# A change to a kernel

A Trainium2 kernel in Tile. Each change is traced through the code before it is run; then its result is given, and at the end why.

## The inputs

The reference program's inputs, by name, type and shape:

~~~text
x: float32 [3327, 512]
adj: int32 [3327, 3327]
L0_gnn_W: float32 [512, 512]
L0_gnn_a: float32 [128]
L0_gnn_gamma: float32 [512]
L0_gnn_beta: float32 [512]
L1_gnn_W_self: float32 [512, 512]
L1_gnn_b_self: float32 [512]
L1_gnn_W_nb: float32 [512, 512]
L1_gnn_b_nb: float32 [512]
L1_gnn_W_comb: float32 [1024, 512]
L1_gnn_b_comb: float32 [512]
L2_gnn_W: float32 [8, 512, 64]
L2_gnn_a1: float32 [8, 64]
L2_gnn_a2: float32 [8, 64]
L3_gnn_W: float32 [8, 512, 64]
L3_gnn_a: float32 [8, 128]
~~~

## The kernel

This version passes the check below. Parts that the changes do not touch are left out, as marked.

~~~python
from contextlib import ExitStack
from itertools import zip_longest
import concourse.bass as bass
import concourse.tile as tile
from concourse import mybir
from concourse.masks import make_identity
from concourse._compat import with_exitstack
F32 = mybir.dt.float32
BF16 = mybir.dt.bfloat16
I32 = mybir.dt.int32
I8 = mybir.dt.int8
U8 = mybir.dt.uint8
U16 = mybir.dt.uint16
AF = mybir.ActivationFunctionType
ALU = mybir.AluOpType
ET = mybir.EngineType
AX = mybir.AxisListType
PSUM = bass.MemoryType.PSUM
DRAM = bass.MemoryType.DRAM
P = 128
H = 8
F = 64
D = H * F
KC = D // P
BANK = 512
ALPHA = 0.2
EPS = 1e-5
OFF = -128.0
NONE = -1.0e30
NQ = 4
RANGE = 7
GB = 64
CAPS = (22, 15, 13, 12, 11, 10, 9, 9, 9) + 4 * (8,) + 6 * (7,) + 11 * (6,) + 21 * (5,) + (4,)
HALF = 64
BATCH = 4
WB = 16
LNB = 5
ROW = H * (F + 1) + H
UNIT = 3
SUNIT = 2
SROWS = 8
SAHEAD = 2
SMALL = 53.0
SHIFT = 20.0
GATS = (("L0_gnn_W", "L0_a_i", "L0_a_j"), ("L2_gnn_W", "L2_gnn_a1", "L2_gnn_a2"), ("L3_gnn_W", "L3_a_i", "L3_a_j"))
@with_exitstack
def general(ctx: ExitStack, tc: tile.TileContext, t: dict, out: bass.AP):
    nc = tc.nc
    N = out.shape[0]
    NP = t["x"].shape[0]
    NB = NP // P
    QW = NP // NQ
    def used(c):
        return min(P, N - c * P)
    n_ranges = -(-NB // RANGE)
    ranges, at = [], 0
# ... lines 57 to 60 left out
    dram = ctx.enter_context(tc.tile_pool(name="dram", bufs=1, space=DRAM))
    const = ctx.enter_context(tc.tile_pool(name="const", bufs=1))
    x1 = dram.tile([NP, D], F32, name="x1")
    x2 = dram.tile([NP, D], F32, name="x2")
    x3 = dram.tile([NP, D], F32, name="x3")
    bias_dram = dram.tile([NP, NP], BF16, name="bias_dram")
    recip_dram = dram.tile([1, NP], F32, name="recip_dram")
    ident = const.tile([P, P], F32, name="ident")
    make_identity(nc, ident)
    ones = const.tile([P, P], F32, name="ones")
    nc.vector.memset(ones, 1.0)
    ones_bf = const.tile([P, P], BF16, name="ones_bf")
    nc.vector.memset(ones_bf, 1.0)
    eps_t = const.tile([P, 1], F32, name="eps_t")
    nc.vector.memset(eps_t, EPS)
    maskT = const.tile([P, NB, NP], I8, name="maskT")
    with tc.tile_pool(name="setup", bufs=2) as sp, tc.tile_pool(name="setup1", bufs=1) as s1, tc.tile_pool(
        name="deg_ps", bufs=1, space=PSUM
    ) as dps:
        nbk = -(-NP // BANK)
        deg_ps = dps.tile([P, nbk, BANK], F32, name="deg_ps")
        for c in range(NB):
            a = sp.tile([P, NP], I32, name="adjT_i", tag="adjT_i")
            nc.sync.dma_start(a, t["adjT"][c * P : (c + 1) * P, :])
            m = sp.tile([P, NP], BF16, name="mask_bf", tag="mask_bf")
# ... lines 86 to 92 left out
        deg = s1.tile([P, NP], F32, name="deg")
# ... lines 94 to 96 left out
        alone = s1.tile([P, NP], BF16, name="alone")
# ... lines 98 to 100 left out
        rec = s1.tile([1, NP], F32, name="rec")
# ... lines 102 to 106 left out
    def normed(pool, xin, c):
        xt = pool.tile([P, D], F32, name="ln_x", tag="ln_x", bufs=3)
        nc.sync.dma_start(xt, xin[c * P : (c + 1) * P, :])
        st = pool.tile([P, nc.vector.BN_STATS_DIM], F32, name="ln_st", tag="ln_st", bufs=3)
        nc.vector.bn_stats(st, xt)
        mv = pool.tile([P, nc.vector.BN_AGGR_DIM], F32, name="ln_mv", tag="ln_mv", bufs=3)
        nc.vector.bn_aggr(mv, st)
        rs = pool.tile([P, 1], F32, name="ln_rs", tag="ln_rs", bufs=3)
        nc.scalar.activation(rs, mv[:, 1:2], AF.Sqrt, bias=eps_t)
        nc.vector.reciprocal(rs, rs)
        nc.vector.tensor_scalar(xt, xt, mv[:, 0:1], rs, ALU.subtract, ALU.mult)
        return xt
    def gat(layer, xin, W, a_i, a_j, finish):
        with ExitStack() as lx:
            keep = lx.enter_context(tc.tile_pool(name=f"keep{layer}", bufs=1))
            ldram = lx.enter_context(tc.tile_pool(name=f"ldram{layer}", bufs=1, space=DRAM))
            d_dram = ldram.tile([H, NP], F32, name=f"d_dram{layer}")
            uv_dram = ldram.tile([2 * H, NP], F32, name=f"uv_dram{layer}")
            V = keep.tile([P, NB, H, F + 1], F32, name=f"V{layer}")
            nc.gpsimd.memset(V[:, :, :, F : F + 1], 1.0)
            sd = keep.tile([P, 2 * H, NB], F32, name=f"sd{layer}")
            d02 = keep.tile([P, H, NB], F32, name=f"d02{layer}")
            uv = keep.tile([P, 2 * H, NB], F32, name=f"uv{layer}")
            def to_rows(pool, psum, src, k, dst):
                flat = src.rearrange("p r c -> p (r c)")
                rows = dst.rearrange("r (c p) -> (r c) p", p=P)
                for s in range(0, k * NB, P):
                    n = min(P, k * NB - s)
                    ps = psum.tile([P, BANK], F32, name="tr_ps", tag="tr_ps")
                    nc.tensor.transpose(ps[:n, :P], flat[:, s : s + n], ident)
                    sb = pool.tile([P, P], F32, name="tr_sb", tag="tr_sb", bufs=2)
                    nc.vector.tensor_copy(sb[:n, :], ps[:n, :P])
                    nc.sync.dma_start(rows[s : s + n, :], sb[:n, :])
            with tc.tile_pool(name=f"proj{layer}", bufs=1) as pp, tc.tile_pool(
                name=f"proj_ps{layer}", bufs=2, space=PSUM
            ) as pps:
                Wt = pp.tile([P, KC, D], F32, name="Wt")
                nc.sync.dma_start(Wt, W.rearrange("(kc p) o -> p kc o", p=P))
                WA = pp.tile([P, KC, 2 * H], F32, name="WA")
                for k, a in enumerate((a_i, a_j)):
                    ab = pp.tile([P, D], F32, name="a_bc", tag="a_bc", bufs=2)
                    nc.sync.dma_start(ab, a.partition_broadcast(P))
                    for kc in range(KC):
                        pr = pp.tile([P, D], F32, name="wa_pr", tag="wa_pr", bufs=2)
# ... lines 151 to 154 left out
                for c in range(NB):
                    xt = normed(pp, xin, c)
                    tp = pps.tile([P, KC, P], F32, name="h_ps", tag="h_ps")
                    for kc in range(KC):
                        nc.tensor.transpose(tp[:, kc, :], xt[:, kc * P : (kc + 1) * P], ident)
                    hT = pp.tile([P, KC, P], F32, name="hT", tag="hT", bufs=2)
                    nc.scalar.activation(hT, tp, AF.Relu)
                    wh = pps.tile([P, D], F32, name="wh_ps", tag="wh_ps")
                    sp_ = pps.tile([P, BANK], F32, name="sd_ps", tag="sd_ps")
# ... lines 164 to 173 left out
            with tc.tile_pool(name=f"mx{layer}", bufs=2) as mp, tc.tile_pool(
                name=f"mx_ps{layer}", bufs=2, space=PSUM
            ) as mps:
                part = mp.tile([P, H, NB, NQ], F32, name="part", tag="part", bufs=1)
                for q in range(NQ):
                    q0 = q * QW
                    rows = []
                    for h in range(H):
                        dr = mp.tile([P, QW], F32, name="d_row", tag="d_row", bufs=H + 2)
                        nc.sync.dma_start(dr, d_dram[h, q0 : q0 + QW].partition_broadcast(P))
                        rows.append(dr)
                    for c in range(NB):
                        mb = mp.tile([P, QW], BF16, name="mb", tag="mb", bufs=3)
                        if layer == 0:
                            a = mp.tile([P, QW], I32, name="adj_i", tag="adj_i", bufs=2)
# ... lines 189 to 193 left out
                        for h in range(H):
                            junk = mp.tile([P, QW], BF16, name="junk", tag="junk", bufs=2)
# ... lines 196 to 198 left out
                m = mp.tile([P, H, NB], F32, name="m", tag="m", bufs=1)
# ... lines 200 to 206 left out
            with tc.tile_pool(name=f"att{layer}", bufs=2) as ap, tc.tile_pool(
                name=f"acc_ps{layer}", bufs=2, space=PSUM
            ) as aps, tc.tile_pool(name=f"ot_ps{layer}", bufs=2, space=PSUM) as ops:
                for r0, nb in ranges:
# ... lines 211 to 213 left out
                    hp = ap.tile([P, RANGE, D], F32, name="hp", tag="hp", bufs=1)
                    for h in range(H):
                        ur = ap.tile([P, RANGE * P], F32, name="u_row", tag="u_row")
                        nc.sync.dma_start(ur[:, :w], uv_dram[h, i0 : i0 + w].partition_broadcast(P))
                        vr = ap.tile([P, RANGE * P], F32, name="v_row", tag="v_row")
                        nc.sync.dma_start(vr[:, :w], uv_dram[H + h, i0 : i0 + w].partition_broadcast(P))
                        acc = aps.tile([P, 2, BANK], F32, name="acc", tag="acc")
                        for c in range(NB):
                            e = ap.tile([P, RANGE * P], F32, name="e", tag="e", bufs=3)
# ... lines 223 to 227 left out
                            pe = ap.tile([P, RANGE * P], F32, name="pe", tag="pe", bufs=2)
# ... lines 229 to 238 left out
                        oT = ap.tile([F + 1, RANGE * P], F32, name="oT", tag="oT", bufs=1)
                        for b in range(ns):
                            nc.scalar.copy(oT[:, b * sw : (b + 1) * sw], acc[: F + 1, b, :sw])
                        tp = ops.tile([P, RANGE, F + 1], F32, name="ot_ps", tag="ot_ps")
# ... lines 243 to 246 left out
                        rd = ap.tile([P, RANGE, 1], F32, name="rd", tag="rd")
# ... lines 248 to 255 left out
    def elu_into(xin, dst):
        def finish(r0, nb, hp, pool):
            for b in range(nb):
                c = r0 + b
                k = used(c) if dst is out else P
                xr = pool.tile([P, D], F32, name="fin_x", tag="fin_x")
                nc.sync.dma_start(xr, xin[c * P : (c + 1) * P, :])
                ng = pool.tile([P, D], F32, name="fin_e", tag="fin_e")
# ... lines 264 to 270 left out
    hp_dram = dram.tile([NP, D], F32, name="hp_dram")
    def spill(r0, nb, hp, pool):
        nc.sync.dma_start(
            hp_dram[r0 * P : (r0 + nb) * P, :].rearrange("(b p) o -> p b o", p=P), hp[:, :nb, :]
        )
    gat(0, t["x"], t["L0_gnn_W"], t["L0_a_i"], t["L0_a_j"], spill)
    with tc.tile_pool(name="bn", bufs=1) as bp, tc.tile_pool(name="bn_ps", bufs=1, space=PSUM) as bps:
        y = bp.tile([P, NB, D], F32, name="bn_y")
        for c in range(NB):
            nc.sync.dma_start(y[:, c, :], hp_dram[c * P : (c + 1) * P, :])
        gam = bp.tile([P, D], F32, name="gam")
        nc.sync.dma_start(gam, t["L0_gnn_gamma"].partition_broadcast(P))
        bet = bp.tile([P, D], F32, name="bet")
        nc.sync.dma_start(bet, t["L0_gnn_beta"].partition_broadcast(P))
        mean_ps = bps.tile([P, D], F32, name="mean_ps")
# ... lines 286 to 288 left out
        mean = bp.tile([P, D], F32, name="bn_mean")
        nc.vector.tensor_scalar_mul(mean, mean_ps, 1.0 / N)
        var_ps = bps.tile([P, D], F32, name="var_ps")
        for c in range(NB):
            k = used(c)
            nc.vector.tensor_tensor(y[:, c, :], y[:, c, :], mean, ALU.subtract)
            sq = bp.tile([P, D], F32, name="bn_sq", tag="bn_sq", bufs=2)
            nc.scalar.activation(sq, y[:, c, :], AF.Square)
            nc.tensor.matmul(var_ps, ones[:k, :], sq[:k, :], start=(c == 0), stop=(c == NB - 1))
        sc = bp.tile([P, D], F32, name="bn_sc")
        nc.scalar.activation(sc, var_ps, AF.Sqrt, bias=eps_t, scale=1.0 / N)
        nc.vector.reciprocal(sc, sc)
        nc.vector.tensor_tensor(sc, sc, gam, ALU.mult)
        for c in range(NB):
            xr = bp.tile([P, D], F32, name="bn_x", tag="bn_x", bufs=3)
# ... lines 304 to 308 left out
    G = 2
    GW = G * P
    JH = 2
    with ExitStack() as sx:
        hh_pool = sx.enter_context(tc.tile_pool(name="sage_h", bufs=1))
        hh = hh_pool.tile([P, NB, D], F32, name="sage_h")
        with tc.tile_pool(name="sage_ln", bufs=1) as lp:
# ... lines 316 to 318 left out
        gp = sx.enter_context(tc.tile_pool(name="sage", bufs=1))
        ags = sx.enter_context(tc.tile_pool(name="sage_agg", bufs=1, space=PSUM))
        gps = sx.enter_context(tc.tile_pool(name="sage_ps", bufs=2, space=PSUM))
        Ws = gp.tile([P, KC, D], F32, name="Ws")
        nc.sync.dma_start(Ws, t["L1_gnn_W_self"].rearrange("(kc p) o -> p kc o", p=P))
        Wn = gp.tile([P, KC, D], F32, name="Wn")
        nc.sync.dma_start(Wn, t["L1_gnn_W_nb"].rearrange("(kc p) o -> p kc o", p=P))
        Wc = gp.tile([P, 2 * KC, D], F32, name="Wc")
        nc.sync.dma_start(Wc, t["L1_gnn_W_comb"].rearrange("(kc p) o -> p kc o", p=P))
        bsn = gp.tile([P, 2, KC], F32, name="bsn")
# ... lines 329 to 331 left out
        bc = gp.tile([P, D], F32, name="bc")
        nc.sync.dma_start(bc, t["L1_gnn_b_comb"].partition_broadcast(P))
        for g0 in range(0, NB, G):
            nb = min(G, NB - g0)
            i0, w = g0 * P, nb * P
            agg = ags.tile([P, KC, BANK], F32, name="agg", tag="agg")
            for j0 in range(0, NB, JH):
                nj = min(JH, NB - j0)
                mf = gp.tile([P, JH, GW], F32, name="mf", tag="mf", bufs=2)
# ... lines 341 to 354 left out
            rr = gp.tile([P, GW], F32, name="rr", tag="rr", bufs=2)
            nc.sync.dma_start(rr[:, :w], recip_dram[0, i0 : i0 + w].partition_broadcast(P))
            aggT = gp.tile([P, KC, GW], F32, name="aggT", tag="aggT")
            for kc in range(KC):
                nc.vector.tensor_tensor(aggT[:, kc, :w], agg[:, kc, :w], rr[:, :w], ALU.mult)
            hT = gp.tile([P, KC, GW], F32, name="sage_hT", tag="sage_hT")
            for b in range(nb):
                tp = gps.tile([P, KC, P], F32, name="sage_tp", tag="sage_tp")
# ... lines 363 to 365 left out
            comb = gp.tile([P, 2, KC, GW], F32, name="comb", tag="comb")
            for k, (Wx, src) in enumerate(((Ws, hT), (Wn, aggT))):
                for fc in range(KC):
                    ps = gps.tile([P, BANK], F32, name="sage_f", tag="sage_tp")
# ... lines 370 to 378 left out
            for b in range(nb):
                c = g0 + b
                xr = gp.tile([P, D], F32, name="sage_x", tag="sage_x", bufs=2)
                nc.sync.dma_start(xr, x1[c * P : (c + 1) * P, :])
                ps = gps.tile([P, D], F32, name="sage_o", tag="sage_o")
# ... lines 384 to 392 left out
                o = gp.tile([P, D], F32, name="sage_out", tag="sage_out", bufs=1)
# ... lines 394 to 398 left out
def products(ctx, tc, t):
    nc = tc.nc
    pool = ctx.enter_context(tc.tile_pool(name="wa", bufs=1))
    WA = pool.tile([P, 3, KC, 2 * H], F32, name="WA")
    ok = pool.tile([1, 1], I32, name="ok")
    with tc.tile_pool(name="wa1", bufs=1) as wp, tc.tile_pool(name="wa_ps", bufs=1, space=PSUM) as wps:
        ones = wp.tile([P, P], F32, name="wa_ones")
        nc.vector.memset(ones, 1.0)
        sq = wp.tile([P, 3, KC, 2, H], F32, name="wa_sq")
        for l, (wn, ai, aj) in enumerate(GATS):
            Wt = wp.tile([P, KC, D], F32, name="wa_w", tag="wa_w", bufs=2)
            nc.sync.dma_start(Wt, t[wn].rearrange("(kc p) o -> p kc o", p=P))
            for k, an in enumerate((ai, aj)):
                ab = wp.tile([P, D], F32, name="wa_bc", tag="wa_bc", bufs=2)
                nc.sync.dma_start(ab, t[an].partition_broadcast(P))
                for kc in range(KC):
                    pr = wp.tile([P, D], F32, name="wa_pr", tag="wa_pr", bufs=2)
# ... lines 416 to 424 left out
        ps = wps.tile([P, 3, 2 * H], F32, name="wa_n")
# ... lines 426 to 434 left out
        m = wp.tile([1, 1], F32, name="wa_m")
# ... lines 436 to 439 left out
    def __init__(self, NP):
        self.G = NP // GB
        assert len(CAPS) == self.G
        self.first, self.n = [], 0
        for cap in CAPS:
            self.first.append(self.n)
            self.n += cap
        self.runs = []
        for g, cap in enumerate(CAPS):
            if self.runs and self.runs[-1][2] == cap:
                self.runs[-1][1] += 1
            else:
                self.runs.append([g, 1, cap])
    def batches(self, g, most):
        cap = CAPS[g]
        n = -(-cap // most)
        at = self.first[g]
        for b in range(n):
            w = cap // n + (b < cap % n)
            yield at, w
            at += w
def constants(ctx, tc, N):
    nc = tc.nc
    const = ctx.enter_context(tc.tile_pool(name="fconst", bufs=1))
    c = {}
    c["ident"] = ident = const.tile([P, P], F32, name="fident")
    make_identity(nc, ident)
    c["ones"] = ones = const.tile([P, P], F32, name="fones")
    nc.vector.memset(ones, 1.0)
    c["eps"] = eps_t = const.tile([P, 1], F32, name="feps")
    nc.vector.memset(eps_t, EPS)
    c["down"] = down = const.tile([P, 1], F32, name="fdown")
    nc.vector.memset(down, -SHIFT)
    c["less"] = less = const.tile([P, 1], F32, name="fless")
    nc.vector.memset(less, -1.0)
    c["real"] = real = const.tile([P, 1], F32, name="freal")
    nc.gpsimd.iota(real, pattern=[[0, 1]], base=0, channel_multiplier=1, allow_small_or_imprecise_dtypes=True)
    nc.vector.tensor_scalar(real, real, float((N - 1) % P), None, ALU.is_le)
    c["pow"] = pw = const.tile([P, WB], F32, name="fpow")
    pi = const.tile([P, WB], I32, name="fpow_i")
# ... lines 480 to 484 left out
    c["bit"] = bit = const.tile([P, WB], U16, name="fbit")
# ... lines 486 to 488 left out
class Projection:
    last, pb = "wh_ps", 1
    def __init__(self, tc, cs, N, wl, xin, W, WA, table, r_dram, pool, psum, hb=2):
        self.__dict__.update(locals())
        nc = tc.nc
        self.Wt = pool.tile([P, KC, D], F32, name="fWt")
        nc.sync.dma_start(self.Wt, W.rearrange("(kc p) o -> p kc o", p=P))
        self.NB = xin.shape[0] // P
        self.hs = pool.tile([P, self.NB, KC], F32, name="hs")
        self.norms = Norms(tc, cs, pool, psum, xin, hb)
    def block(self, c):
        nc, pp, pps, WA, wl = self.tc.nc, self.pool, self.psum, self.WA, self.wl
        hT = self.norms.block(c, self.hs)
        wh = pps.tile([P, D], F32, name="wh_ps", tag="wh_ps", bufs=1)
        sd = pps.tile([P, BANK], F32, name="sd_ps", tag="sd_ps", bufs=1)
        for kc in range(KC):
            nc.tensor.matmul(sd[:, :H], hT[:, kc, :], WA[:, wl, kc, H:], start=(kc == 0), stop=(kc == KC - 1))
        for kc in range(KC):
            nc.tensor.matmul(sd[:H, P : 2 * P], WA[:, wl, kc, :H], hT[:, kc, :], start=(kc == 0), stop=(kc == KC - 1))
        for kc in range(KC):
            nc.tensor.matmul(wh, hT[:, kc, :], self.Wt[:, kc, :], start=(kc == 0), stop=(kc == KC - 1))
        row = pp.tile([P, ROW], F32, name="v_row", tag="v_row", bufs=3)
        V = row[:, : H * (F + 1)].rearrange("p (h f) -> p h f", f=F + 1)
        nc.scalar.activation(V[:, :, F : F + 1], sd[:, :H].rearrange("p (h o) -> p h o", o=1), AF.Exp)
        nc.scalar.activation(row[:, H * (F + 1) :], sd[:, :H], AF.Exp, scale=-0.8, bias=self.cs["down"])
        rr = pp.tile([H, P], F32, name="r_row", tag="r_row", bufs=2)
        nc.vector.tensor_scalar(rr, sd[:H, P : 2 * P], -SMALL, SMALL, ALU.max, ALU.min)
        nc.scalar.activation(rr, rr, AF.Exp, scale=0.8, bias=self.cs["down"][:H])
        n = P // GB
        nc.sync.dma_start(
            self.r_dram[c * n : (c + 1) * n, :, :].rearrange("g h i -> h g i"), rr.rearrange("h (g i) -> h g i", i=GB)
# ... lines 520 to 523 left out
    def end(self):
        nc, pp = self.tc.nc, self.pool
        hm = pp.tile([P, KC], F32, name="hm")
        nc.vector.tensor_reduce(hm, self.hs.rearrange("p c k -> p k c"), AX.X, ALU.add)
        mp = self.psum.tile([P, D], F32, name="mean_ps", tag=self.last, bufs=self.pb)
        for kc in range(KC):
            nc.tensor.matmul(mp[0:1, :], hm[:, kc : kc + 1], self.Wt[:, kc, :], start=(kc == 0), stop=(kc == KC - 1))
        mean = pp.tile([1, D], F32, name="mean")
# ... lines 532 to 536 left out
def rsqrt(nc, pool, cs, v, scale=1.0, bufs=3):
    n = v.shape[1]
    y = pool.tile([P, n], F32, name="rs_y", tag=f"rs_y{n}", bufs=bufs)
    g = pool.tile([P, n], F32, name="rs_g", tag=f"rs_g{n}", bufs=bufs)
    nc.scalar.activation(g, v, AF.Ln, scale=scale, bias=cs["eps"])
    nc.scalar.activation(y, g, AF.Exp, scale=-0.5)
    def step():
        h = pool.tile([P, n], F32, name="rs_h", tag=f"rs_h{n}", bufs=bufs)
        nc.vector.tensor_scalar(h, v, -0.5 * scale, -0.5 * EPS, ALU.mult, ALU.add)
        if n == 1:
            nc.vector.tensor_scalar(g, y, y, h, ALU.mult, ALU.mult)
        else:
            nc.vector.tensor_tensor(g, y, y, ALU.mult)
            nc.vector.tensor_tensor(g, g, h, ALU.mult)
        nc.vector.scalar_tensor_tensor(y, g, 1.5, y, ALU.add, ALU.mult)
        return y
    return step
class Following:
    def __init__(self, tc, cs, N, wl, W, WA, table, r_dram, pool, psum, pb=1):
        self.__dict__.update(locals())
        nc = tc.nc
        self.NB = table.shape[0] // P
        self.Wt = pool.tile([P, KC, D], F32, name=f"fWt{wl}")
        nc.sync.dma_start(self.Wt, W.rearrange("(kc p) o -> p kc o", p=P))
        self.hs = pool.tile([P, self.NB, KC], F32, name=f"hs{wl}")
        self.early, self.ready = [], []
    def begin(self, c, xt):
        self.early.append(self.norm(c, xt))
    def tick(self):
        if self.ready and next(self.ready[0], None) is None:
            self.ready.pop(0)
        for g in list(self.early):
            hx = next(g)
            if hx is not None:
                self.early.remove(g)
                self.ready.append(self.rest(*hx))
    def drain(self):
        while self.early or self.ready:
            self.tick()
        self.end()
    last = "p_ps"
    end = Projection.end
    def norm(self, c, xt):
        nc, pp, cs = self.tc.nc, self.pool, self.cs
        junk = pp.tile([P, D], F32, name="ln_j", tag="ln_j", bufs=1)
        st = pp.tile([P, 4], F32, name="ln_s", tag="ln_s", bufs=3)
        nc.scalar.activation(junk, xt, AF.Identity, accum_out=st[:, 0:1])
        nc.scalar.mul(st[:, 1:2], st[:, 0:1], -1.0 / D)
        nc.scalar.activation(junk, xt, AF.Square, bias=st[:, 1:2], accum_out=st[:, 2:3])
        step = rsqrt(nc, pp, cs, st[:, 2:3], 1.0 / D)
        yield
        y = step()
        if c == self.NB - 1:
            nc.vector.tensor_tensor(y, y, cs["real"], ALU.mult)
        yield
        hx = pp.tile([P, D], F32, name="ln_h", tag="ln_h", bufs=3)
        nc.scalar.mul(st[:, 3:4], st[:, 1:2], y)
        nc.scalar.activation(hx, xt, AF.Identity, scale=y, bias=st[:, 3:4])
        yield c, hx
    def rest(self, c, hx):
        nc, pp, WA, wl = self.tc.nc, self.pool, self.WA, self.wl
        tp = self.psum.tile([P, KC, P], F32, name="p_ps", tag="p_ps", bufs=self.pb)
        for kc in range(KC):
            nc.tensor.transpose(tp[:, kc, :], hx[:, kc * P : (kc + 1) * P], self.cs["ident"])
        hT = pp.tile([P, KC, P], F32, name="hT", tag="hT", bufs=2)
        for kc in range(KC):
            nc.scalar.activation(hT[:, kc, :], tp[:, kc, :], AF.Relu, accum_out=self.hs[:, c, kc : kc + 1])
        yield True
        sd = self.psum.tile([P, BANK], F32, name="p_sd", tag="p_ps", bufs=self.pb)
        for kc in range(KC):
            nc.tensor.matmul(sd[:, :H], hT[:, kc, :], WA[:, wl, kc, H:], start=(kc == 0), stop=(kc == KC - 1))
        for kc in range(KC):
            nc.tensor.matmul(sd[:H, P : 2 * P], WA[:, wl, kc, :H], hT[:, kc, :], start=(kc == 0), stop=(kc == KC - 1))
        row = pp.tile([P, ROW], F32, name="v_row", tag="v_row", bufs=2)
        V = row[:, : H * (F + 1)].rearrange("p (h f) -> p h f", f=F + 1)
        nc.scalar.activation(V[:, :, F : F + 1], sd[:, :H].rearrange("p (h o) -> p h o", o=1), AF.Exp)
        nc.scalar.activation(row[:, H * (F + 1) :], sd[:, :H], AF.Exp, scale=-0.8, bias=self.cs["down"])
        rr = pp.tile([H, P], F32, name="r_row", tag="r_row", bufs=2)
        nc.scalar.copy(rr, sd[:H, P : 2 * P])
        yield True
        nc.vector.tensor_scalar(rr, rr, -SMALL, SMALL, ALU.max, ALU.min)
        wh = self.psum.tile([P, D], F32, name="p_wh", tag="p_ps", bufs=self.pb)
        for kc in range(KC):
            nc.tensor.matmul(wh, hT[:, kc, :], self.Wt[:, kc, :], start=(kc == 0), stop=(kc == KC - 1))
        yield True
        nc.scalar.activation(rr, rr, AF.Exp, scale=0.8, bias=self.cs["down"][:H])
        n = P // GB
        nc.sync.dma_start(
            self.r_dram[c * n : (c + 1) * n, :, :].rearrange("g h i -> h g i"), rr.rearrange("h (g i) -> h g i", i=GB)
        )
# ... lines 627 to 629 left out
        yield None
class Norms:
    def __init__(self, tc, cs, pool, psum, xin, hb):
        self.__dict__.update(locals())
        self.NB = xin.shape[0] // P
        self.have = {}
    def prepare(self, c0):
# ... lines 637 to 639 left out
        mv = pool.tile([P, LNB, nc.vector.BN_AGGR_DIM], F32, name="ln_mv", tag="ln_mv", bufs=2)
        ng = pool.tile([P, LNB, 1], F32, name="ln_ng", tag="ln_ng", bufs=2)
        for k in range(n):
            c = c0 + k
            xt = pool.tile([P, D], F32, name="ln_x", tag="ln_x", bufs=LNB + 3)
            nc.sync.dma_start(xt, self.xin[c * P : (c + 1) * P, :])
            st = pool.tile([P, nc.vector.BN_STATS_DIM], F32, name="ln_st", tag="ln_st", bufs=3)
# ... lines 647 to 655 left out
    def block(self, c, hs):
# ... lines 657 to 659 left out
        xt, rs, ng = self.have.pop(c)
        nc.scalar.activation(xt, xt, AF.Identity, scale=rs, bias=ng)
        tp = self.psum.tile([P, KC, P], F32, name="h_ps", tag="h_ps", bufs=self.hb)
        for kc in range(KC):
            nc.tensor.transpose(tp[:, kc, :], xt[:, kc * P : (kc + 1) * P], self.cs["ident"])
        hT = pool.tile([P, KC, P], F32, name="hT", tag="hT", bufs=2)
        for kc in range(KC):
# ... lines 667 to 669 left out
def lists(ctx, tc, t, ls, cs, N, ok, table, proj, idx, rdeg):
    nc = tc.nc
    NP = t["adj"].shape[0]
    NB = NP // P
    G, NCH = ls.G, ls.n
# ... lines 675 to 677 left out
    KH = W2 // P
    NT = -(-NCH // P)
    NW = P // WB
    PG = P // GB
    ident = cs["ident"]
    dram = ctx.enter_context(tc.tile_pool(name="lists_dram", bufs=1, space=DRAM))
    la = dram.tile([NT * P, P], F32, name="list_a")
    lb = dram.tile([NT * P, P], F32, name="list_b")
    with tc.tile_pool(name="lset", bufs=1) as lp:
        rev = lp.tile([P, P], F32, name="rev")
        ri = lp.tile([P, P], I32, name="rev_i")
        nc.gpsimd.iota(ri, pattern=[[1, P]], base=1 - P, channel_multiplier=1)
        nc.vector.tensor_scalar(rev, ri, 0.0, None, ALU.is_equal)
        mir = lp.tile([P, NT * P], F32, name="mir")
# ... lines 692 to 701 left out
        wi = lp.tile([P, NW], I32, name="wsel_i")
        wsel = lp.tile([P, NW], BF16, name="wsel")
        pw = lp.tile([P, 1], F32, name="wsel_p")
        nc.vector.tensor_reduce(pw, cs["pow"], AX.X, ALU.add)
        nc.gpsimd.iota(wi, pattern=[[-WB, NW]], base=0, channel_multiplier=1)
        lo = lp.tile([P, NW], F32, name="wsel_lo")
        hi = lp.tile([P, NW], F32, name="wsel_hi")
# ... lines 709 to 712 left out
        pos = lp.tile([rows, W2], F32, name="pos")
        nc.gpsimd.iota(pos, pattern=[[1 << bits, W2]], base=1 << bits, channel_multiplier=0, allow_small_or_imprecise_dtypes=True)
        one = lp.tile([rows, W2], F32, name="one")
        nc.gpsimd.memset(one, 1.0)
        half = lp.tile([rows, 1], F32, name="half")
        nc.vector.memset(half, 0.0)
        nc.vector.memset(half[HALF:, :], 1.0)
        none = lp.tile([rows, W2], F32, name="none")
        at = lp.tile([rows, W2], I32, name="at")
        with tc.tile_pool(name="lset0", bufs=1) as ap:
            act = ap.tile([P, NB, G], F32, name="act")
            words = ap.tile([P, NB, NB, NW], U16, name="words")
            with tc.tile_pool(name="lset_ps", bufs=2, space=PSUM) as lps:
                for c in range(NB):
                    a = ap.tile([P, NP], I32, name="adj_i", tag="adj_i", bufs=3)
                    nc.sync.dma_start(a, t["adj"][c * P : (c + 1) * P, :])
                    m = ap.tile([P, NP], BF16, name="adj_b", tag="adj_b", bufs=2)
                    nc.vector.tensor_scalar(m, a, 0.0, None, ALU.is_gt)
                    junk = ap.tile([P, NP], BF16, name="adj_s", tag="adj_s", bufs=1)
                    nc.scalar.activation(junk, m, AF.Copy, accum_out=rdeg[:, c : c + 1])
                    nc.vector.tensor_scalar(m[:, N : N + 1], rdeg[:, c : c + 1], 0.0, None, ALU.is_equal)
                    ps = lps.tile([P, NB, NW], F32, name="words_ps", tag="words_ps")
# ... lines 735 to 752 left out
            with tc.tile_pool(name="cnt_ps", bufs=1, space=PSUM) as lps:
                cnt = lps.tile([rows, KH * P], F32, name="cnt")
# ... lines 755 to 763 left out
        shift = lp.tile([rows, W2], F32, name="shift")
        nc.vector.tensor_tensor_scan(shift, one, none, 0.0, ALU.mult, ALU.add)
        had = lp.tile([rows, 1], F32, name="had")
# ... lines 767 to 769 left out
        bit = lp.tile([rows, W2], I32, name="bit")
        mov = lp.tile([rows, W2], I32, name="mov")
# ... lines 772 to 782 left out
        zero = lp.tile([P, P], F32, name="zero")
        nc.gpsimd.memset(zero, 0.0)
        ra = lp.tile([P, NT, P], F32, name="rows_a")
        rb = lp.tile([P, NT, P], F32, name="rows_b")
# ... lines 787 to 801 left out
        with tc.tile_pool(name="lset2_ps", bufs=2, space=PSUM) as lps:
            slots = lp.tile([P, NT * P], F32, name="slots")
            per = lp.tile([P, NT, NT * P], F32, name="perm")
            for q in range(NT):
                nc.vector.tensor_scalar(per[:, q, :], mir, float(q * P), None, ALU.is_equal)
            tb = lp.tile([P, NT * P], F32, name="tb")
            assert NT * P <= BANK
            pa = lps.tile([P, BANK], F32, name="pa", tag="pa")
# ... lines 810 to 812 left out
            pb = lps.tile([P, BANK], F32, name="pb", tag="pb")
# ... lines 814 to 818 left out
            nv = lp.tile([P, NCH], F32, name="nv")
# ... lines 820 to 822 left out
            hp_ = lps.tile([1, rows], F32, name="had_ps", tag="pa")
            nc.tensor.matmul(hp_, had, ident[:rows, :rows], start=True, stop=True)
            hr = lp.tile([1, rows], F32, name="had_row")
            nc.vector.tensor_copy(hr, hp_)
            nc.vector.tensor_tensor(hr[:, :G], hr[:, :G], hr[:, HALF:], ALU.add)
            capr = lp.tile([1, G], F32, name="cap_row")
# ... lines 829 to 831 left out
            over = lp.tile([1, 1], F32, name="over")
            nc.vector.tensor_reduce(over, hr[:, :G], AX.X, ALU.max)
            fit = lp.tile([1, 1], I32, name="fit")
# ... lines 835 to 837 left out
def sparse(ctx: ExitStack, tc: tile.TileContext, t: dict, out: bass.AP, WA, ls, cs, idx, rdeg, first):
    nc = tc.nc
    N = out.shape[0]
    NP = t["x"].shape[0]
    NB = NP // P
    NCH = ls.n
    PG = P // GB
    def used(c):
        return min(P, N - c * P)
    dram = ctx.enter_context(tc.tile_pool(name="fdram", bufs=1, space=DRAM))
    x1 = dram.tile([NP, D], F32, name="fx1")
    x2 = dram.tile([NP, D], F32, name="fx2")
    x3 = dram.tile([NP, D], F32, name="fx3")
    keep = ctx.enter_context(tc.tile_pool(name="fkeep", bufs=1))
    ones = cs["ones"]
    eps_t = cs["eps"]
    mask = keep.tile([P, NCH, GB], U8, name="mask")
    def gather(dst, src, k):
        nc.gpsimd.indirect_dma_start(
            out=dst, out_offset=None, in_=src[:, :], in_offset=bass.IndirectOffsetOnAxis(ap=idx[:, k : k + 1], axis=0)
        )
    def attend(layer, table, r_dram, finish, tick=lambda: None, home=None):
# ... lines 860 to 866 left out
        with tc.tile_pool(name=f"fatt{layer}", bufs=2) as ap, tc.tile_pool(
            name=f"facc_ps{layer}", bufs=2, space=PSUM
        ) as aps, tc.manual_schedule(engines={ET.PE, ET.DVE, ET.Activation}):
            rows, rrs, rbs, accs, ends = {}, {}, {}, {}, []
            def fetch(g):
                if g < ls.G:
                    rr = ap.tile([1, H * GB], F32, name="r_one", tag="r_one", bufs=3)
                    nc.sync.dma_start(rr, r_dram[g : g + 1, :, :].rearrange("g h i -> g (h i)"))
                    rrs[g] = rr
            def spread(g):
                if g < ls.G:
                    rb = aps.tile([P, H * GB], F32, name="r_bc", tag="r_bc", bufs=2)
                    nc.tensor.matmul(rb, ones[0:1, :], rrs.pop(g), start=True, stop=True)
                    rbs[g] = rb.rearrange("p (h i) -> p h i", i=GB)
            def ending(g, hps={}):
                b, u = divmod(g, PG)
                if u == 0:
                    hps[b] = home[:, b, :] if home is not None else None
                    if home is None:
                        hp_ = ap.tile([P, D], F32, name="fhp", tag="hp", bufs=3)
                        hps[b] = hp_
                hp, o0 = hps[b], u * GB
                fin = finish(b, hp, ap)
                if u == PG - 1:
                    next(fin)
                yield
                sm = ap.tile([P, sw], F32, name="sums", tag="sums", bufs=4)
                nc.scalar.copy(sm, accs.pop(g)[:, :sw])
                sm = sm.rearrange("p (q x) -> p q x", x=F + 1)
                yield
                rd = ap.tile([P, hq, 1], F32, name="rd", tag="rd", bufs=4)
                nc.vector.reciprocal(rd, sm[:, :, F : F + 1])
                yield
                for v in range(PG):
                    mine = slice(v * GB, (v + 1) * GB)
                    for q in range(hq):
                        h = q * PG + v
                        nc.scalar.mul(hp[o0 : o0 + GB, h * F : (h + 1) * F], sm[mine, q, 0:F], rd[mine, q, :])
                yield
                if u == PG - 1:
                    del hps[b]
                    yield from fin
            def later():
                for e in list(ends):
                    if next(e, 0) == 0:
                        ends.remove(e)
                tick()
# ... lines 914 to 916 left out
            def load(i):
# ... lines 918 to 920 left out
                gi = ap.tile([P, UNIT, width], I32, name="rows", tag="rows", bufs=6)
# ... lines 922 to 924 left out
                if layer == 0:
                    nw = GB // WB
                    on = ap.tile([P, UNIT, nw, WB], U16, name="on", tag="on")
# ... lines 928 to 935 left out
            for i, (g, k0, n, begins, stops) in enumerate(units):
# ... lines 937 to 939 left out
                mx = aps.tile([P, UNIT, H, GB], F32, name="mx", tag="mx", bufs=1)
# ... lines 941 to 946 left out
                wt = ap.tile([P, UNIT, H, GB], F32, name="wgt", tag="wgt", bufs=3)
# ... lines 948 to 950 left out
                if begins:
                    fetch(g + 2)
                    acc = aps.tile([P, BANK], F32, name="facc", tag="acc")
# ... lines 954 to 971 left out
    def following(lx, layer, wl, W, pb=1):
        table = dram.tile([NP, ROW], I32, name=f"table{layer}")
        r_dram = dram.tile([ls.G, H, GB], F32, name=f"r_dram{layer}")
        pp = lx.enter_context(tc.tile_pool(name=f"fproj{layer}", bufs=1))
        pps = lx.enter_context(tc.tile_pool(name=f"fproj_ps{layer}", bufs=1, space=PSUM))
        return Following(tc, cs, N, wl, W, WA, table, r_dram, pp, pps, pb)
    def elu_into(xin, dst, then=lambda c, xt: None):
        def finish(c, hp, pool):
            k = used(c) if dst is out else P
            xr = pool.tile([P, D], F32, name="fin_x", tag="fin_x", bufs=4)
            nc.sync.dma_start(xr, xin[c * P : (c + 1) * P, :])
            ex = pool.tile([P, D], F32, name="fin_e", tag="fin_e", bufs=2)
# ... lines 984 to 992 left out
    wx_dram = dram.tile([2, KC, P, D], F32, name="wx_dram")
    h_dram = dram.tile([NP, D], F32, name="h_dram")
    with ExitStack() as mx:
        mid = mx.enter_context(tc.tile_pool(name="fmid", bufs=1))
        y = mid.tile([P, NB, D], F32, name="bn_y")
        bias = mid.tile([P, D], F32, name="sage_b")
        gam = mid.tile([P, D], F32, name="gam")
        bet = mid.tile([P, D], F32, name="bet")
        whole = []
        def beside(wp, wps):
# ... lines 1003 to 1005 left out
            for k, (wn, bn) in enumerate((("L1_WsT", "L1_gnn_b_self"), ("L1_WnT", "L1_gnn_b_nb"))):
                Wc = wp.tile([P, KC, D], F32, name="fWc", tag="fWc", bufs=1)
                nc.sync.dma_start(Wc, t["L1_gnn_W_comb"][k * D : (k + 1) * D, :].rearrange("(kc p) o -> p kc o", p=P))
                bcol = wp.tile([P, KC, 1], F32, name="b_col", tag="b_col", bufs=1)
# ... lines 1010 to 1012 left out
                b_bc = wp.tile([P, KC, P], F32, name="b_bc", tag="b_bc", bufs=1)
                nc.scalar.copy(b_bc, bcol.to_broadcast([P, KC, P]))
                ps = wps.tile([P, D], F32, name="fb_ps", tag="beside", bufs=1)
# ... lines 1016 to 1019 left out
                for fc in range(KC):
                    WT = wp.tile([P, KC, P], F32, name="fWT", tag="fWT", bufs=2)
                    nc.sync.dma_start(WT, t[wn][:, fc * P : (fc + 1) * P].rearrange("(kc p) o -> p kc o", p=P))
                    yield
                    ps = wps.tile([P, D], F32, name="fwx_ps", tag="beside", bufs=1)
# ... lines 1025 to 1027 left out
                    w = wp.tile([P, D], F32, name="fwx", tag="fwx", bufs=1)
                    nc.scalar.copy(w, ps)
                    nc.sync.dma_start(wx_dram[k, fc, :, :], w)
            mean_ps = wps.tile([P, D], F32, name="bmean_ps", tag="beside", bufs=1)
# ... lines 1032 to 1038 left out
        mean = mid.tile([P, D], F32, name="bn_mean")
        with tc.tile_pool(name="beside", bufs=1) as wp, tc.tile_pool(name="beside_ps", bufs=1, space=PSUM) as wps:
            bg = beside(wp, wps)
            def done(c, hp, pool):
                yield
                whole.append(c)
                yield
# ... lines 1046 to 1048 left out
        Wx = mid.tile([P, 2, KC, D], F32, name="fWx")
        nc.sync.dma_start(Wx, wx_dram.rearrange("k kc p o -> p k kc o"))
        proj = following(mx, 2, 1, t["L2_gnn_W"], 2)
        gp = mx.enter_context(tc.tile_pool(name="fsage", bufs=2))
        gps = mx.enter_context(tc.tile_pool(name="fsage_ps", bufs=2, space=PSUM))
        two = [P, 2, D]
        with tc.tile_pool(name="fbn", bufs=1) as bp:
            var_ps = gps.tile([P, D], F32, name="var_ps", tag="n_ps")
            for c in range(0, NB, 2):
                d = bp.tile(two, F32, name="bn_d", tag="bn_d", bufs=2)
# ... lines 1059 to 1063 left out
            var = bp.tile([P, D], F32, name="bn_var")
# ... lines 1065 to 1068 left out
        with tc.tile_pool(name="fln", bufs=1) as bp:
            def normed(c):
                xr = bp.tile(two, F32, name="bn_x", tag="bn_x", bufs=3)
# ... lines 1072 to 1077 left out
                mv = bp.tile([P, 2, nc.vector.BN_AGGR_DIM], F32, name="ln_mv", tag="ln_mv", bufs=3)
                for i in range(2):
                    st = bp.tile([P, nc.vector.BN_STATS_DIM], F32, name="ln_st", tag="ln_st", bufs=3)
# ... lines 1081 to 1085 left out
                ng = bp.tile([P, 2, 1], F32, name="ln_ng", tag="ln_ng", bufs=3)
# ... lines 1087 to 1090 left out
            def own(c):
                tp = gps.tile([P, KC, P], F32, name="h_ps", tag="a_ps")
                for kc in range(KC):
                    nc.tensor.transpose(tp[:, kc, :], y[:, c, kc * P : (kc + 1) * P], cs["ident"])
                hT = bp.tile([P, KC, P], F32, name="hT", tag="hT", bufs=2)
                nc.scalar.copy(hT, tp)
                ps = gps.tile([P, D], F32, name="s_ps", tag="n_ps")
                for kc in range(KC):
                    nc.tensor.matmul(ps, hT[:, kc, :], Wx[:, 0, kc, :], start=(kc == 0), stop=(kc == KC - 1))
                nc.vector.tensor_tensor(y[:, c, :], ps, bias, ALU.add)
# ... lines 1101 to 1108 left out
        def ending(b, acc):
            ag = gp.tile([P, D], F32, name="s_ag", tag="s_ag")
            nc.scalar.mul(ag, acc, rdeg[:, b : b + 1])
            yield
            tp = gps.tile([P, KC, P], F32, name="a_ps", tag="a_ps")
            for kc in range(KC):
                nc.tensor.transpose(tp[:, kc, :], ag[:, kc * P : (kc + 1) * P], cs["ident"])
            aT = gp.tile([P, KC, P], F32, name="aT", tag="aT")
            nc.scalar.copy(aT, tp)
            yield
            ps = gps.tile([P, D], F32, name="n_ps", tag="n_ps")
            for kc in range(KC):
                nc.tensor.matmul(ps, aT[:, kc, :], Wx[:, 1, kc, :], start=(kc == 0), stop=(kc == KC - 1))
            xr = gp.tile([P, D], F32, name="fsage_x", tag="sage_x", bufs=3)
            nc.sync.dma_start(xr, x1[b * P : (b + 1) * P, :])
            yield
            o = gp.tile([P, D], F32, name="s_o", tag="s_o", bufs=3)
            nc.vector.tensor_tensor(o, ps, y[:, b, :], ALU.add)
            nc.vector.scalar_tensor_tensor(o, o, 0.0, xr, ALU.max, ALU.add)
            nc.sync.dma_start(x2[b * P : (b + 1) * P, :], o)
            proj.begin(b, o)
        def tick():
            for e in list(ends):
                if next(e, 0) == 0:
                    ends.remove(e)
            proj.tick()
# ... lines 1135 to 1139 left out
        def load(i):
# ... lines 1141 to 1143 left out
            for u, kn in enumerate(parts[i][1]):
                if kn is not None:
                    k0, n = kn
                    zt = gp.tile([P, SUNIT, D], F32, name="z_rows", tag="z_rows", bufs=SROWS)
                    mf = gp.tile([P, SUNIT, GB], F32, name="z_mask", tag="z_mask", bufs=SROWS)
# ... lines 1149 to 1155 left out
        for i, (b, _, begins, stops) in enumerate(parts):
            load(i + SAHEAD)
            if begins:
                acc = gps.tile([P, D], F32, name="sage_acc", tag="sage_acc")
# ... lines 1160 to 1178 left out
def gnn_stack(tc: tile.TileContext, t: dict, out: bass.AP):
    with ExitStack() as ctx:
        tc.nc.scalar.preload_act_table_set("natural_log_exp_and_others")
        WA, ok = products(ctx, tc, t)
        N, NP = out.shape[0], t["x"].shape[0]
        ls = Lists(NP)
        cs = constants(ctx, tc, N)
        kp = ctx.enter_context(tc.tile_pool(name="first", bufs=1))
        ldram = ctx.enter_context(tc.tile_pool(name="first_dram", bufs=1, space=DRAM))
        table = ldram.tile([NP, ROW + NP // WB // 2], I32, name="table0")
        r_dram = ldram.tile([ls.G, H, GB], F32, name="r_dram0")
        idx = kp.tile([P, ls.n], I32, name="idx")
        rdeg = kp.tile([P, NP // P], F32, name="rdeg")
        with tc.tile_pool(name="fproj0", bufs=1) as pp, tc.tile_pool(name="fproj_ps0", bufs=1, space=PSUM) as pps:
# ... lines 1193 to 1199 left out
def kernel(**inputs):
# ... lines 1201 to 1206 left out
    def padded(a, shape):
        b = np.zeros(shape, a.dtype)
        b[tuple(slice(0, s) for s in a.shape)] = a
        return b
    def by_head(a):
        return np.ascontiguousarray(np.broadcast_to(a, (H, F))).reshape(D)
# ... lines 1213 to 1243 left out
    for k, a in laid.items():
        arrays[f"in_{k}"] = a
        t[k] = nc.dram_tensor(f"in_{k}", a.shape, mybir.dt.from_np(a.dtype), kind="ExternalInput").ap()
    out = nc.dram_tensor("out", (n, D), F32, kind="ExternalOutput").ap()
# ... lines 1248 to 1252 left out
~~~

## The check

Each version is built for the chip and then run in the instruction-level simulator with its race detector on. The run must end, and the outputs must be finite and agree with the reference within bounds. A version can fail by a data race, a semaphore race, a deadlock, NaN or inf, wrong values, a read of memory that it has not written, or a refusal by the build. The simulator fills memory that was never written with NaN and refuses most reads of bytes that still belong to an earlier tile. Tile gives a tile its slot at its first write; tiles of one tag take their slots in the order in which the code first writes them, while other ready work may be reordered; a deadlock over slots is found when the kernel is built. The race detector takes semaphore waits and drains, with what follows from them, as order. Queue order serves between TensorE's matmuls and transposes, except in the row-tile case below; on another engine it does not order a compute instruction's write after an earlier compute instruction's read, whatever the distance. It also counts as data races, when nothing orders them, two engines on one PSUM bank and 32-partition quadrant, reads included; two matmuls from different row tiles of one tiling mode into one bank and quadrant; and two Pool instructions in which different Q7 cores both read or both write the same 16 partitions, the cores being counted from each operand's start partition. A wait on an engine's compute instruction covers its earlier compute instructions. Most reads of SBUF or PSUM bytes last written under another tensor's name are refused, padding included.

## Change 1, to the kernel above

~~~diff
--- before.py
+++ after.py
@@ -7,6 +7,7 @@
 from concourse._compat import with_exitstack
 F32 = mybir.dt.float32
 BF16 = mybir.dt.bfloat16
+F32R = mybir.dt.float32r
 I32 = mybir.dt.int32
 I8 = mybir.dt.int8
 U8 = mybir.dt.uint8
@@ -502,21 +503,24 @@
         wh = pps.tile([P, D], F32, name="wh_ps", tag="wh_ps", bufs=1)
         sd = pps.tile([P, BANK], F32, name="sd_ps", tag="sd_ps", bufs=1)
         for kc in range(KC):
-            nc.tensor.matmul(sd[:, :H], hT[:, kc, :], WA[:, wl, kc, H:], start=(kc == 0), stop=(kc == KC - 1))
-        for kc in range(KC):
-            nc.tensor.matmul(sd[:H, P : 2 * P], WA[:, wl, kc, :H], hT[:, kc, :], start=(kc == 0), stop=(kc == KC - 1))
+            nc.tensor.matmul(sd[:, : 2 * H], hT[:, kc, :], WA[:, wl, kc, :], start=(kc == 0), stop=(kc == KC - 1))
         for kc in range(KC):
             nc.tensor.matmul(wh, hT[:, kc, :], self.Wt[:, kc, :], start=(kc == 0), stop=(kc == KC - 1))
         row = pp.tile([P, ROW], F32, name="v_row", tag="v_row", bufs=3)
         V = row[:, : H * (F + 1)].rearrange("p (h f) -> p h f", f=F + 1)
-        nc.scalar.activation(V[:, :, F : F + 1], sd[:, :H].rearrange("p (h o) -> p h o", o=1), AF.Exp)
-        nc.scalar.activation(row[:, H * (F + 1) :], sd[:, :H], AF.Exp, scale=-0.8, bias=self.cs["down"])
-        rr = pp.tile([H, P], F32, name="r_row", tag="r_row", bufs=2)
-        nc.vector.tensor_scalar(rr, sd[:H, P : 2 * P], -SMALL, SMALL, ALU.max, ALU.min)
-        nc.scalar.activation(rr, rr, AF.Exp, scale=0.8, bias=self.cs["down"][:H])
+        d = sd[:, H : 2 * H]
+        nc.scalar.activation(V[:, :, F : F + 1], d.rearrange("p (h o) -> p h o", o=1), AF.Exp)
+        nc.scalar.activation(row[:, H * (F + 1) :], d, AF.Exp, scale=-0.8, bias=self.cs["down"])
+        sf = pp.tile([P, H], F32, name="s_col", tag="s_col", bufs=2)
+        nc.vector.tensor_scalar(sf, sd[:, :H], -SMALL, SMALL, ALU.max, ALU.min)
+        rs = halves(nc, pp, self.cs, sf)
+        nc.tensor.transpose(sd[: 2 * H, P : 2 * P], rs(), self.cs["ident"])
+        rr = pp.tile([2 * H, P], F32, name="r_row", tag="r_row", bufs=2)
+        nc.scalar.copy(rr, sd[: 2 * H, P : 2 * P])
         n = P // GB
         nc.sync.dma_start(
-            self.r_dram[c * n : (c + 1) * n, :, :].rearrange("g h i -> h g i"), rr.rearrange("h (g i) -> h g i", i=GB)
+            self.r_dram[c * n : (c + 1) * n, :, :, :].rearrange("g t h i -> (t h) g i"),
+            rr.rearrange("h (g i) -> h g i", i=GB),
         )
         for h in range(H):
             nc.scalar.mul(V[:, h, 0:F], wh[:, h * F : (h + 1) * F], V[:, h, F : F + 1])
@@ -551,6 +555,15 @@
         nc.vector.scalar_tensor_tensor(y, g, 1.5, y, ALU.add, ALU.mult)
         return y
     return step
+def halves(nc, pool, cs, sf):
+    rf = pool.tile([P, H], F32, name="r_full", tag="r_full", bufs=2)
+    rs = pool.tile([P, 2, H], F32, name="r_half", tag="r_half", bufs=2)
+    nc.scalar.activation(rf, sf, AF.Exp, scale=0.8, bias=cs["down"])
+    nc.scalar.copy(rs.bitcast(F32R)[:, 0, :], rf)
+    def other():
+        nc.vector.tensor_tensor(rs.bitcast(F32R)[:, 1, :], rf, rs[:, 0, :], ALU.subtract)
+        return rs.rearrange("p t h -> p (t h)")
+    return other
 class Following:
     def __init__(self, tc, cs, N, wl, W, WA, table, r_dram, pool, psum, pb=1):
         self.__dict__.update(locals())
@@ -563,8 +576,9 @@
     def begin(self, c, xt):
         self.early.append(self.norm(c, xt))
     def tick(self):
-        if self.ready and next(self.ready[0], None) is None:
-            self.ready.pop(0)
+        for _ in range(min(2, len(self.ready))):
+            while self.ready and next(self.ready[0]) is None:
+                self.ready.pop(0)
         for g in list(self.early):
             hx = next(g)
             if hx is not None:
@@ -604,29 +618,35 @@
         yield True
         sd = self.psum.tile([P, BANK], F32, name="p_sd", tag="p_ps", bufs=self.pb)
         for kc in range(KC):
-            nc.tensor.matmul(sd[:, :H], hT[:, kc, :], WA[:, wl, kc, H:], start=(kc == 0), stop=(kc == KC - 1))
-        for kc in range(KC):
-            nc.tensor.matmul(sd[:H, P : 2 * P], WA[:, wl, kc, :H], hT[:, kc, :], start=(kc == 0), stop=(kc == KC - 1))
+            nc.tensor.matmul(sd[:, : 2 * H], hT[:, kc, :], WA[:, wl, kc, :], start=(kc == 0), stop=(kc == KC - 1))
         row = pp.tile([P, ROW], F32, name="v_row", tag="v_row", bufs=2)
         V = row[:, : H * (F + 1)].rearrange("p (h f) -> p h f", f=F + 1)
-        nc.scalar.activation(V[:, :, F : F + 1], sd[:, :H].rearrange("p (h o) -> p h o", o=1), AF.Exp)
-        nc.scalar.activation(row[:, H * (F + 1) :], sd[:, :H], AF.Exp, scale=-0.8, bias=self.cs["down"])
-        rr = pp.tile([H, P], F32, name="r_row", tag="r_row", bufs=2)
-        nc.scalar.copy(rr, sd[:H, P : 2 * P])
+        d = sd[:, H : 2 * H]
+        nc.scalar.activation(V[:, :, F : F + 1], d.rearrange("p (h o) -> p h o", o=1), AF.Exp)
+        nc.scalar.activation(row[:, H * (F + 1) :], d, AF.Exp, scale=-0.8, bias=self.cs["down"])
+        sf = pp.tile([P, H], F32, name="s_col", tag="s_col", bufs=2)
+        nc.scalar.copy(sf, sd[:, :H])
         yield True
-        nc.vector.tensor_scalar(rr, rr, -SMALL, SMALL, ALU.max, ALU.min)
+        nc.vector.tensor_scalar(sf, sf, -SMALL, SMALL, ALU.max, ALU.min)
         wh = self.psum.tile([P, D], F32, name="p_wh", tag="p_ps", bufs=self.pb)
         for kc in range(KC):
             nc.tensor.matmul(wh, hT[:, kc, :], self.Wt[:, kc, :], start=(kc == 0), stop=(kc == KC - 1))
         yield True
-        nc.scalar.activation(rr, rr, AF.Exp, scale=0.8, bias=self.cs["down"][:H])
-        n = P // GB
-        nc.sync.dma_start(
-            self.r_dram[c * n : (c + 1) * n, :, :].rearrange("g h i -> h g i"), rr.rearrange("h (g i) -> h g i", i=GB)
-        )
+        rs = halves(nc, pp, self.cs, sf)
         for h in range(H):
             nc.scalar.mul(V[:, h, 0:F], wh[:, h * F : (h + 1) * F], V[:, h, F : F + 1])
         nc.sync.dma_start(self.table[c * P : (c + 1) * P, :ROW], row.bitcast(I32))
+        yield True
+        tr = self.psum.tile([2 * H, P], F32, name="p_tr", tag="p_ps", bufs=self.pb)
+        nc.tensor.transpose(tr, rs(), self.cs["ident"])
+        yield True
+        rr = pp.tile([2 * H, P], F32, name="r_row", tag="r_row", bufs=2)
+        nc.scalar.copy(rr, tr)
+        n = P // GB
+        nc.sync.dma_start(
+            self.r_dram[c * n : (c + 1) * n, :, :, :].rearrange("g t h i -> (t h) g i"),
+            rr.rearrange("h (g i) -> h g i", i=GB),
+        )
         yield None
 class Norms:
     def __init__(self, tc, cs, pool, psum, xin, hb):
@@ -870,13 +890,13 @@
             rows, rrs, rbs, accs, ends = {}, {}, {}, {}, []
             def fetch(g):
                 if g < ls.G:
-                    rr = ap.tile([1, H * GB], F32, name="r_one", tag="r_one", bufs=3)
-                    nc.sync.dma_start(rr, r_dram[g : g + 1, :, :].rearrange("g h i -> g (h i)"))
+                    rr = ap.tile([2, H * GB], F32, name="r_two", tag="r_two", bufs=3)
+                    nc.sync.dma_start(rr, r_dram[g, :, :, :].rearrange("t h i -> t (h i)"))
                     rrs[g] = rr
             def spread(g):
                 if g < ls.G:
                     rb = aps.tile([P, H * GB], F32, name="r_bc", tag="r_bc", bufs=2)
-                    nc.tensor.matmul(rb, ones[0:1, :], rrs.pop(g), start=True, stop=True)
+                    nc.tensor.matmul(rb, ones[0:2, :].bitcast(F32R), rrs.pop(g).bitcast(F32R), start=True, stop=True)
                     rbs[g] = rb.rearrange("p (h i) -> p h i", i=GB)
             def ending(g, hps={}):
                 b, u = divmod(g, PG)
@@ -971,7 +991,7 @@
                 later()
     def following(lx, layer, wl, W, pb=1):
         table = dram.tile([NP, ROW], I32, name=f"table{layer}")
-        r_dram = dram.tile([ls.G, H, GB], F32, name=f"r_dram{layer}")
+        r_dram = dram.tile([ls.G, 2, H, GB], F32, name=f"r_dram{layer}")
         pp = lx.enter_context(tc.tile_pool(name=f"fproj{layer}", bufs=1))
         pps = lx.enter_context(tc.tile_pool(name=f"fproj_ps{layer}", bufs=1, space=PSUM))
         return Following(tc, cs, N, wl, W, WA, table, r_dram, pp, pps, pb)
@@ -1186,7 +1206,7 @@
         kp = ctx.enter_context(tc.tile_pool(name="first", bufs=1))
         ldram = ctx.enter_context(tc.tile_pool(name="first_dram", bufs=1, space=DRAM))
         table = ldram.tile([NP, ROW + NP // WB // 2], I32, name="table0")
-        r_dram = ldram.tile([ls.G, H, GB], F32, name="r_dram0")
+        r_dram = ldram.tile([ls.G, 2, H, GB], F32, name="r_dram0")
         idx = kp.tile([P, ls.n], I32, name="idx")
         rdeg = kp.tile([P, NP // P], F32, name="rdeg")
         with tc.tile_pool(name="fproj0", bufs=1) as pp, tc.tile_pool(name="fproj_ps0", bufs=1, space=PSUM) as pps:
~~~

### Trace

1. Hunks in order.
 - `F32R` is added as a name.
 - `Projection.block`: two `sd` groups become one into `sd[:, : 2 * H]`. New SBUF tags are `s_col`, `r_full`, `r_half`. A transpose goes into `sd[: 2 * H, P : 2 * P]`. `r_row` grows from 8 to 16 partitions, and the `r_dram` store now indexes a 4-D tile.
 - `halves`: new, ScalarE then VectorE, writing `rs` through a `F32R` view.
 - `Following.tick`: up to two passes of the `while` per tick.
 - `Following.rest`: same regrouping, two more stages, and a new PSUM tile `p_tr` in tag `p_ps`.
 - `fetch`/`spread`: `r_one` `[1, 512]` becomes `r_two` `[2, 512]`; the matmul has K=2 and float32r views.
 - Both `r_dram` tiles gain a dimension of 2.

2. Column roles. Before, `WA[..., H:]` went to `sd[:, :H]` for the exponentials, and `WA[..., :H]` was the row quantity. Now one matmul with all 16 columns puts the row quantity in columns 0–7 and the other in 8–15. `d = sd[:, H : 2 * H]` feeds both exponentials, and `sf` takes `sd[:, :H]`. The roles agree. Output is `[128, 16]`: `hT[:, kc, :]` is `[128, 128]` stationary and `WA[:, wl, kc, :]` is `[128, 16]` moving.

3. Does the transpose into the same bank destroy anything in `block`? Its output is partitions 0–15, columns 128–255, disjoint from columns 0–15. The Trainium skill (PSUM) says `first_mm` clears bits, not data, and the accumulation over `kc` has stopped by then, so lost bits cost nothing. The bank hazard remains: ScalarE reads `d`, VectorE reads `sd[:, :H]`, TensorE writes. All are accesses to the one tile `sd`, whose same-bank accesses by two engines Tile serializes. The transpose also needs `rs()`, which needs `rf`, which needs `sf`. The next block's `sd` (bufs=1) waits for the last reader, `nc.scalar.copy(rr, sd[: 2 * H, P : 2 * P])`.

4. `halves`, first writes. `rf` `[128, 8]` is wholly written by the Exp. `rs[:, 0, :]` is written by ScalarE through the float32r view. `rs[:, 1, :]` is written by VectorE when `other()` runs. In `nc.tensor.transpose(..., rs(), ...)` the argument is evaluated first, so the subtraction is recorded ahead of the transpose. Both halves, all 16 columns, are written before TensorE reads them, under one tile name. VectorE's two inputs start at partition 0. The subtraction reads ScalarE's half across engines, a dependency Tile gives a semaphore.

5. Arithmetic. The clamp is ±53, so the exponent runs from -0.8·53-20 = -62.4 to 22.4. That is about 8e-28 to 5e9; a remainder thousands of times smaller is still a normal fp32 number. `rs` holds the rounded value and the rounded remainder, so their sum keeps nearly fp32 accuracy. The bias `cs["down"]` now covers 128 partitions, as declared. No NaN source appears.

6. Transpose shape: `[128, 16]` in, identity `[128, 128]`, output `[16, 128]`, fp32 in and out. Row index is `t * 8 + h` from `"p t h -> p (t h)"`. The store views rr as `[16, 2, 64]`. The destination `"g t h i -> (t h) g i"` has t stride 512 and h stride 64; 8·64 = 512, so `(t h)` merges with step 64. Trip c=0 writes groups 0–1, c=13 writes 26–27, c=25 writes 50–51; G is 52. Each group gets all 2·8·64 elements.

7. The reader: `r_dram[g, :, :, :]` as `"t h i -> t (h i)"` gives `[2, 512]`, filling `r_two`. `spread` contracts partitions 0–1 with `ones[0:2, :]`, giving hi+lo on every partition of `[128, 512]`: 2048 bytes, exactly one bank. Indices are h·64+i as before, so the later view is unchanged. `r_two` costs no more per partition than `r_one`.

8. Float32r legality. Stationary and moving operands are both float32r views, and 1.0 is exact under any rounding. The values in `rr` were rounded in `rs`, then passed through an fp32 transpose, an fp32 copy and two same-dtype DMAs. Could the build insist that the immediate producer of a float32r operand writes float32r? `ones` comes from an fp32 memset and `rr` from an fp32 DMA, so such a test would refuse both. The Trainium skill does not say such a rule exists. This stays open as the chief residual risk. No DMA casts, since its views stay `F32`.

9. `tick`: can `next(self.ready[0])` raise StopIteration? `rest` yields True five times and then None. On None it is popped at once and never resumed. The `while` then starts the following generator or stops on an empty list. `range(min(2, len))` is fixed at entry, but an emptied list only makes the `while` false. `drain` still empties both lists.

10. Backlog, since `ln_h` has three slots. With five-chunk groups and `SUNIT = 2`, a block would be about three ticks apart if each tick takes one unit per half; the part-building lines are left out. Let A become ready at the end of tick 0, B at 3, C at 6. Ticks 1–3 take A's stages 1–3. Tick 4 takes A4 and A5, because B is now present. Tick 5 takes A's None with B1, then B2. Tick 6 takes B3, tick 7 B4 and B5, tick 8 B's None with C1, then C2. The pattern repeats, with at most two ready. At two units per group in `attend` (four ticks per block), ticks 1–4 take A1–A4 and tick 5 takes A5, then None with B1. That is steady also, so three slots are not exhausted on these patterns.

11. PSUM slots with `pb=1`. Only `ready[0]` advances, so stages of different blocks never interleave. Slot order is `tp`, `sd`, `p_wh`, `p_tr`, next `tp`. Readers are recorded before each next first write: Relu before `sd`; the exponentials and `sf` copy before `wh`; the `scalar.mul` loop before `p_tr`; `nc.scalar.copy(rr, tr)` before the next transposes. Under the manual order on TensorE, VectorE and ScalarE, every wait points backward in recorded order. The one-slot case has no cycle.

12. New stage chain: `rf` and the hi copy on ScalarE in stage 4, the subtraction on VectorE then the transpose in stage 5, the copy in stage 6. The removed row-wise clamp and Exp are replaced by `sf` before `halves`. `s_col` lives from stage 2 to 4 and `r_half` from 4 to 5, both sequential with two slots. The `v_row` store still follows all its writes.

13. Space: three tags at two slots add 256 bytes per partition before padding; `r_row` is no wider, and `p_tr` fits the existing bank slot. The full total cannot be formed. Lines of `end` and `attend` are partly left out and no claim rests on them.

14. Weighing: layout, order, slot and generator checks all close. The riskiest new access is the two-row float32r matmul in `spread`; its bytes are closed by the two-row fetch and the `(t h)` store, while a producer-rounding refusal remains conceivable but unsupported. The forecast is a pass, with a build refusal as the next likeliest result.

Verdict before the run: it passes the check (chance of passing: 66 in 100).

### Result

The version passed the check. It also gave the right result on a Trainium2 chip.

## Why change 1 passed

A near version deadlocked:

~~~text
DeadlockException: Deadlock detected!
Tile p_ps_20986 (needed by I-20987, InstMatmult from kernel.py::613) is waiting for a slot of tag 'p_ps' (without tag= or offset=, a tile's tag is its name) of pool 'fproj_ps3' (bufs=1); all of that tag's slots are held by p_tr_20975.
Tile ln_h_20978 (needed by I-20980, InstActivation from kernel.py::607) is waiting for a slot of tag 'ln_h' (without tag= or offset=, a tile's tag is its name) of pool 'fproj3' (bufs=3); all of that tag's slots are held by ln_h_20459, ln_h_20687, ln_h_20884.
If the tiles on a line above must be live at the same time, raise bufs= for their tag or give some of them another tag.
[cut]
~~~

From that version to this one:

~~~diff
--- before.py
+++ after.py
@@ -577,6 +577,7 @@
         self.early.append(self.norm(c, xt))
     def tick(self):
-        while self.ready and next(self.ready[0]) is None:
-            self.ready.pop(0)
+        for _ in range(min(2, len(self.ready))):
+            while self.ready and next(self.ready[0]) is None:
+                self.ready.pop(0)
         for g in list(self.early):
             hx = next(g)
~~~

The place that could break is the backlog of normalised blocks waiting in `ready`. `rest` now has five `yield True` stages before `yield None`. `attend` with five-chunk groups and `UNIT = 3` gives two units per group, so a block arrives about every four ticks. At one stage per tick, `ready` grows by a tick per block, while `ln_h` has `bufs=3`.

The near version ran `while self.ready and next(self.ready[0]) is None` once per tick, and its message shows the end of that. `ln_h_20978`, for I-20980, waits on three held tiles. `p_ps_20986`, for I-20987, waits on `p_tr_20975`. Likely chain: `nc.scalar.copy(rr, tr)`, which frees `p_tr`, is recorded behind I-20980 on ScalarE under `tc.manual_schedule`. The transposes that would free the oldest `ln_h` wait behind `p_tr`. The message prints the two waits; the link through ScalarE order comes from the code.

`for _ in range(min(2, len(self.ready)))` takes a second step whenever two blocks are ready, so the backlog stays at two and the three slots suffice. The deciding rule is that a slot is freed only after its tile's last access, here its last reader; the message states the slot wait.

The trace in hindsight. The forecast was right. Step 10 decided it: it ran `tick` by hand and found at most two blocks ready, against three `ln_h` slots. Recounted, its four-tick case holds: A1–A4, then A5 and None with B1. The three-tick pattern also recounts.

One sentence of step 13 is too strong: it says that no claim rests on the left-out lines of `attend`, but step 10's four ticks per block rest on them.

Step 10's three-tick spacing rested on left-out part-building lines and was marked so. Step 14 named the float32r matmul in `spread` as the riskiest access; the near run shows the `ln_h` backlog was the closer edge. The pass settles step 8's doubt: the build accepts float32r views of `ones` and `rr`. Step 11's PSUM order, with `pb=1`, held as well.

To carry over. When a change adds yielded stages to a generator stepped once per tick, compare stages per block with ticks between arrivals, and count how many tiles wait in the queue against their tag's `bufs`. Under a manual engine order, a queue deeper than that can close a slot cycle.
